# A change to a kernel

A Trainium2 kernel in raw Bass. Each change is traced through the code before it is run; then its result is given, and at the end why.

## The inputs

From the reference program:

~~~python
kernel_name = 'mk_seq_preln_d1_jaxref_r8_1b1e2f'
_drawn_inputs = setup_inputs
def setup_inputs(seed: int=0):
    np.random.seed(seed)
    _w = jnp.asarray
    def _L0_attn_setup():
        import jax, jax.numpy as jnp
        import numpy as np
        B, T, D = (2, 256, 128)
        H = 16
        HD = D // H
        key = jax.random.key(seed)
        ks = jax.random.split(key, 6)
        s = D ** (-0.5)
        x = jax.random.normal(ks[0], (B, T, D), dtype=jnp.float32)
        Wq = jax.random.normal(ks[1], (D, D), dtype=jnp.float32) * s
        Wk = jax.random.normal(ks[2], (D, D), dtype=jnp.float32) * s
        Wv = jax.random.normal(ks[3], (D, D), dtype=jnp.float32) * s
        Wo = jax.random.normal(ks[4], (D, D), dtype=jnp.float32) * s
        bo = jnp.zeros((D,), dtype=jnp.float32)
        return {'x': x, 'Wq': Wq, 'Wk': Wk, 'Wv': Wv, 'Wo': Wo, 'bo': bo}
    _L0_attn_in = _L0_attn_setup()
    def _L0_ffn_setup():
        import jax, jax.numpy as jnp
        import numpy as np
        TEMPERATURE = 1.0
        TOPK = 2
        key = jax.random.key(seed)
        ks = jax.random.split(key, 6)
        S, B, H, F, E = (256, 4, 128, 512, 8)
        x = jax.random.normal(ks[0], (S, B, H), dtype=jnp.float32)
        gate_w = jax.random.normal(ks[1], (E, H), dtype=jnp.float32) * (1.0 / np.sqrt(H))
        w1 = jax.random.normal(ks[2], (E, H, F), dtype=jnp.float32) * (1.0 / np.sqrt(H))
        b1 = jnp.zeros((E, F), dtype=jnp.float32)
        w2 = jax.random.normal(ks[3], (E, F, H), dtype=jnp.float32) * (1.0 / np.sqrt(F))
        b2 = jnp.zeros((E, H), dtype=jnp.float32)
        return {'x': x, 'gate_w': gate_w, 'w1': w1, 'b1': b1, 'w2': w2, 'b2': b2}
    _L0_ffn_in = _L0_ffn_setup()
    _d = {'L0_attn_x': _L0_attn_in['x'], 'L0_attn_Wq': _L0_attn_in['Wq'], 'L0_attn_Wk': _L0_attn_in['Wk'], 'L0_attn_Wv': _L0_attn_in['Wv'], 'L0_attn_Wo': _L0_attn_in['Wo'], 'L0_attn_bo': _L0_attn_in['bo'], 'L0_ffn_gate_w': _L0_ffn_in['gate_w'], 'L0_ffn_w1': _L0_ffn_in['w1'], 'L0_ffn_b1': _L0_ffn_in['b1'], 'L0_ffn_w2': _L0_ffn_in['w2'], 'L0_ffn_b2': _L0_ffn_in['b2']}
    _x0 = _d['L0_attn_x']
    _d['L0_attn_x'] = jax.random.normal(jax.random.fold_in(jax.random.key(seed), 1), (8, 512, 128), dtype=_x0.dtype)
    del _x0
    return _d
def setup_inputs(seed=0):
    import zlib
    import numpy as np
    out = dict(_drawn_inputs(seed))
    spreads = {'L0_attn_bo': (0.0, 0.1), 'L0_ffn_b1': (0.0, 0.274), 'L0_ffn_b2': (0.0, 0.1)}
    factors = {}
    for name, (base, spread) in spreads.items():
        noise = np.random.default_rng([zlib.crc32(name.encode()), seed]).standard_normal(out[name].shape)
        drawn = base * np.exp(spread * noise) if base else spread * noise
        out[name] = jnp.asarray(drawn.astype(out[name].dtype))
    for name, factor in factors.items():
        out[name] = (out[name] * factor).astype(out[name].dtype)
    return out
~~~

## The kernel

This version passes the check below. Parts that the changes do not touch are left out, as marked.

~~~python
from contextlib import ExitStack
import concourse.bass as bass
from concourse import mybir
F32 = mybir.dt.float32
BF16 = mybir.dt.bfloat16
U32 = mybir.dt.uint32
I32 = mybir.dt.int32
ALU = mybir.AluOpType
ACT = mybir.ActivationFunctionType
AX_X = mybir.AxisListType.X
P = 128
BATCH, T, D = 8, 512, 128
HEADS = 16
HD = D // HEADS
CH = T // P
TILES = BATCH * CH
GROUPS = 4
# ... lines 18 to 28 stand in the diff
NEG = -3.0e38
E, F, TOPK = 8, 512, 2
FC = F // P
# ... lines 32 to 34 left out
FULL_BLOCKS = tuple(n * T // P for n in SORTED)
# ... lines 36 to 38 left out
NSLOTS = SLOT_ENDS[-1]
FIRST_SLOTS = -(-(KNOWN * T * TOPK - E * (P - 1)) // P)
SLOTS = (FIRST_SLOTS, NSLOTS - FIRST_SLOTS)
# ... lines 42 to 49 left out
ROUNDS = -(-NSLOTS // ROUND)
# ... lines 51 to 64 left out
def on_ring_of(tasks, bank):
    return len(range(bank, tasks, RING))
# ... lines 67 to 84 stand in the diff
PT_COLS = NPROB * T
NORMALISE = [(0, 9), (1, 2), (1, 4), (1, 6)]
KEY_BLOCKS = (0, 1, 3, 2)
def at_least(eng, sem, n):
    if not isinstance(n, int) or n > 0:
        eng.wait_ge(sem, n)
def score_turn(s, a):
    return (s * NSCORE + a) % RING, (s * NSCORE + a) // RING
# ... lines 93 to 95 left out
def layer(nc, x, wq, wk, wv, wo, bo, gate_w, w1, b1, w2, b2, out):
    with ExitStack() as ctx:
        def sb(name, shape, dt=F32):
            return ctx.enter_context(nc.sbuf_tensor(name, shape, dt))
        def ps(name, shape):
            return ctx.enter_context(nc.psum_tensor(name, shape, F32))
        def sem(name):
            return ctx.enter_context(nc.semaphore(name))
        def sems(name, n):
            return [sem(f"{name}{i}") for i in range(n)]
# ... lines 106 to 117 left out
        bo_b = sb("bo_b", [P, D])
        identf = sb("identf", [P, P])
# ... lines 120 to 126 stand in the diff
        qrest = sb("qrest", [P, 2, T])
        krest = sb("krest", [P, 2, T])
        pad_row = sb("pad_row", [P, XW])
# ... lines 130 to 142 stand in the diff
        attn = sb("attn", [P, CH, D])
        w1_sb = sb("w1_sb", [P, E, F])
# ... lines 145 to 161 left out
        base = cst[:, INT0[1]:INT0[2]]
# ... lines 163 to 171 left out
        lg = sb("lg", [P, TILES, E + 1])
        rmax, best2 = sb("rmax", [P, CH]), sb("best2", [P, CH])
# ... lines 174 to 180 stand in the diff
        need = sb("need", [P, E, CAP - 1])
        full, full_ends, full_gap, full0 = (sb(n, [P, E]) for n in ("full", "full_ends", "full_gap", "full0"))
# ... lines 183 to 186 left out
        fill = sb("fill", [P, E], I32)
# ... lines 188 to 201 left out
        y_t = Qs[:, :, :, :].rearrange("p g h t -> p (g h t)").bitcast(F32)[:, 0:Y_RING * D].rearrange("p (n d) -> p n d", n=Y_RING)
        yg = [v_all[:, :, :].rearrange("p t d -> p (t d)")[:, b * CH * TOPK * D:(b + 1) * CH * TOPK * D] for b in range(4)] \
            + [PT[:, b * CH * TOPK * D:(b + 1) * CH * TOPK * D] for b in range(4)]
# ... lines 205 to 212 stand in the diff
        psM = ps("psM", [P, 512])
        ps_v = [psO, psM]
        late = psS[:, 1, :]
        banks = [psT[:, 0, :], psT[:, 1, :], psT[:, 2, :], psS[:, 2, :]]
        xT_bank, q_bank, k_bank, v_bank = (
# ... lines 218 to 224 stand in the diff
        q_ready, q_first, q_rest, q_second, qsplit_done = (
            sem(n) for n in ("q_ready", "q_first", "q_rest", "q_second", "qsplit_done"))
        k_ready, k_first, k_rest, k_second, ksplit_done = (
            sem(n) for n in ("k_ready", "k_first", "k_rest", "k_second", "ksplit_done"))
        v_ready, v_copied = sem("v_ready"), sem("v_copied")
        q_stored, k_stored = sems("q_stored", 2), sems("k_stored", 2)
        xb_done = sem("xb_done")
        qk_loaded, shift_loaded = sems("qk_loaded", GROUPS), sems("shift_loaded", GROUPS)
        v_loaded = sem("v_loaded")
        scores_ready, scores_used = sems("scores_ready", RING), sems("scores_used", RING)
        shift_step, shift_split = sem("shift_step"), sems("shift_split", 2)
        shiftT_ready, shiftT_copied = sem("shiftT_ready"), sem("shiftT_copied")
        prob_ready, prob_done, masked = sems("prob_ready", RING), sems("prob_done", RING), sem("masked")
        pv_first, pv_done = sem("pv_first"), sem("pv_done")
        heads_copied, headsT_ready, rsum_done, normed = (sem(n) for n in ("heads_copied", "headsT_ready", "rsum_done", "normed"))
        attnT_ready, attnT_copied, o_ready, x2_done = (sem(n) for n in ("attnT_ready", "attnT_copied", "o_ready", "x2_done"))
        out_done, pool_turn, sp_turn = sem("out_done"), sem("pool_turn"), sem("sp_turn")
        moe_in, turned_ready, turned_copied = sem("moe_in"), sem("turned_ready"), sem("turned_copied")
        x_score_step, x_scored, scored, scaled = (sem(n) for n in ("x_score_step", "x_scored", "scored", "scaled"))
        pads_set, xs_cleared, filled = sem("pads_set"), sem("xs_cleared"), sem("filled")
        roots_ready, stats_done, moments_done, guess_step, root_step = (
            sem(n) for n in ("roots_ready", "stats_done", "moments_done", "guess_step", "root_step"))
        best_step, second_step, place_step, full_step = (sem(n) for n in ("best_step", "second_step", "place_step", "full_step"))
        counts_kept, blocks_listed = sem("counts_kept"), sem("blocks_listed")
        iotas, sort_consts, tokens_set = sem("iotas"), sem("sort_consts"), sem("tokens_set")
        xn2_ready, xn2_last, logits_kept = sem("xn2_ready"), sem("xn2_last"), sem("logits_kept")
        picks_done, ranks_ready, ranks_kept, placed, routed, exp_done = (
            sem(n) for n in ("picks_done", "ranks_ready", "ranks_kept", "placed", "routed", "exp_done"))
        scattered, combined, best_added = sems("scattered", 2), sem("combined"), sem("best_added")
        results_loaded, tile_loaded = sems("results_loaded", BATCH - 1), sems("tile_loaded", CH)
        row_found, xs_loaded = sem("row_found"), sems("xs_loaded", ROUND)
# ... lines 256 to 273 stand in the diff
            for c in range(first, first + CH // 2):
                t = TILES - CH + c
                rows = token_y[t * P * TOPK:(t + 1) * P * TOPK, :].rearrange("(p k) d -> p (k d)", k=TOPK)
                eng.dma_start(yg[BATCH - 1][:, c, :, :].rearrange("p k d -> p (k d)"), rows).then_inc(tile_loaded[c], 16)
        def expert_reader(eng):
# ... lines 279 to 291 left out
        def _(sp):
            x_v = x.rearrange("b (c p) d -> b p c d", p=P)
            sp.dma_start(x_all[:, 0:CH, :], x_v[0]).then_inc(x_in[0], 16)
            for dst, src in ((wq_sb, wq), (wk_sb, wk), (wv_sb, wv)):
                sp.dma_start(dst[:, 0:D], src).then_inc(w_in, 16)
# ... lines 297 to 301 left out
            sp.dma_start(b1_rows[:, :], b1.rearrange("e (c p) -> (e c) p", p=P)).then_inc(gate_in, 16)
            sp.dma_start(b2_b[:, :], b2.rearrange("e d -> (e d)").partition_broadcast(P)).then_inc(moe_in, 16)
# ... lines 304 to 323 stand in the diff
                load_q(sp, 0, g)
                load_k(sp, 0, g)
            load_shift(0, 0)
            load_q(sp, 0, 3)
            load_k(sp, 0, 3)
# ... lines 329 to 376 left out
            def results_of(b, end):
                for n in range(Y_RING):
                    sp.wait_ge(y_scattered[n], on_ring(n, end) * 16)
                rows = token_y[b * CH * P * TOPK:(b + 1) * CH * P * TOPK, :].rearrange("(t p k) d -> p t (k d)", p=P, k=TOPK)
# ... lines 381 to 387 left out
            stored = 0
# ... lines 389 to 406 left out
        def _(pool):
            def own_wait():
                pool.sem_inc(pool_turn, 1)
# ... lines 410 to 432 stand in the diff
            pool.memset(tri[:, :], 0.0).then_inc(const_step, 1)
# ... lines 434 to 440 stand in the diff
            for i, (pattern, first) in enumerate([([[1, E]], -E), ([[CAP * P, E]], 0), ([[CAP, E]], 0),
                                                  ([[CAP * P, E], [P, CAP - 1]], 0), ([[1, SLOTS[1]]], 0)]):
                pool.iota(ints[:, INT0[i]:INT0[i + 1]], pattern=pattern, base=first, channel_multiplier=0).then_inc(iotas, 1)
            def third_k(b):
# ... lines 445 to 447 left out
                pool.tensor_tensor(kparts[:, u, 2, :], krest[:, u, :], kparts[:, u, 1, :], ALU.subtract).then_inc(ksplit_done, 1)
            def add_bias(b):
# ... lines 450 to 452 left out
                pool.tensor_tensor(xs, xs, bo_b[:, :].unsqueeze(1).to_broadcast([P, CH, D]), ALU.add).then_inc(xb_done, 1)
            def score_x(b):
# ... lines 455 to 461 left out
                pool.tensor_tensor(x_scores[:, tiles, :], v_all[:, tiles, D:D + E],
                                   std[:, tiles].unsqueeze(2).to_broadcast([P, CH, E]), ALU.mult).then_inc(x_score_step, 1)
                pool.wait_ge(x_score_step, b + 1)
                pool.tensor_tensor(x_scores[:, tiles, :], x_scores[:, tiles, :],
                                   gate_bo[:, :].unsqueeze(1).to_broadcast([P, CH, E]), ALU.add).then_inc(x_scored, 1)
            def load_v(b, g):
                own_wait()
                for c in range(CH):
                    last = pool.tensor_copy(Vs[:, g, c, :, 0:HD],
                                            v_all[:, b * CH + c, g * 32:(g + 1) * 32].rearrange("p (h d) -> p h d", d=HD))
                last.then_inc(v_loaded, 1)
            def mask(s, i):
# ... lines 474 to 480 stand in the diff
                                   pattern=[[0, GH], [1, P]], channel_multiplier=-1).then_inc(masked, 1)
            def split_shift(s, g):
                par = g % 2
                bank, turn = score_turn(s, NSCORE - 1)
# ... lines 485 to 499 stand in the diff
                pool.wait_ge(placed, b + 1)
# ... lines 501 to 504 left out
                pool.indirect_dma_start(
                    out=xs_dram, out_offset=bass.IndirectOffsetOnAxis(ap=place[:, b, k, c:c + 1], axis=0),
# ... lines 507 to 512 left out
            def step(b, g, first, last):
# ... lines 514 to 550 left out
                    score_x(b + AHEAD_QKV)
# ... lines 552 to 558 stand in the diff
            third_k(1)
# ... lines 560 to 575 left out
            for i in range(NSLOTS):
# ... lines 577 to 579 left out
                if i in SCATTERS:
# ... lines 581 to 592 stand in the diff
            def copy_xn(b, bank):
                act.wait_ge(xT_ready, b + 1)
                at_least(act, k_ready, b - 1 if b < AHEAD_QKV else b)
                act.activation(xnT[:, min(b, 1), :], bank, ACT.Copy).then_inc(xT_copied, 1)
            def first_q(b, bank):
                act.wait_ge(q_ready, b + 1)
                at_least(act, q_stored[b % 2], b // 2 * Q_STORES)
                act.activation(qparts[:, b % 2, 0, :], bank, ACT.Copy, scale=SCALE).then_inc(q_first, 1)
            def second_q(b):
                act.wait_ge(q_rest, b + 1)
                act.activation(qparts[:, b % 2, 1, :], qrest[:, b % 2, :], ACT.Copy).then_inc(q_second, 1)
            def first_k(b, bank):
                act.wait_ge(k_ready, b + 1)
                at_least(act, k_stored[b % 2], b // 2 * K_STORES)
                act.activation(kparts[:, b % 2, 0, :], bank, ACT.Copy).then_inc(k_first, 1)
            def second_k(b):
                act.wait_ge(k_rest, b + 1)
                act.activation(kparts[:, b % 2, 1, :], krest[:, b % 2, :], ACT.Copy).then_inc(k_second, 1)
            def copy_v(b, bank):
                act.wait_ge(v_ready, b + 1)
                act.activation(v_all[:, b * CH:(b + 1) * CH, 0:D], bank.rearrange("p (c d) -> p c d", d=D), ACT.Copy)\
                    .then_inc(v_copied, 1)
            def copy_v_scores(b):
                act.wait_ge(v_ready, b + 1)
                for n, bank in enumerate((psO, psM)):
                    t0 = b * CH + n * CH // 2
                    last = act.activation(v_all[:, t0:t0 + CH // 2, :].rearrange("p c d -> p (c d)"),
                                          bank[:, 0:CH // 2 * (D + E)], ACT.Copy)
# ... lines 621 to 636 stand in the diff
            copy_xn(1, xT_bank[1])
            second_q(0)
            copy_v(0, v_bank[0])
# ... lines 640 to 648 stand in the diff
            act.activation(turned[:, :], psO[:, 0:TURNED], ACT.Copy).then_inc(turned_copied, 1)
            act.wait_ge(turned_ready, 2)
            act.activation(wv_sb[:, D:D + E], psO[:, TURNED:TURNED + E], ACT.Copy).then_inc(turned_copied, 1)
            root(2 * CH, TILES, 3)
            act.wait_ge(turned_ready, 3)
            act.activation(wo_sb[:, D:D + E], psO[:, TURNED + E:TURNED + 2 * E], ACT.Copy)
            act.activation(gate_bo[:, :], psO[:, TURNED + 2 * E:TURNED + 3 * E], ACT.Copy)
# ... lines 656 to 664 stand in the diff
                if n == 0:
                    at_least(act, pv_first, s)
                if n == GH:
                    at_least(act, pv_done, s)
                act.activation(PT[:, n * T:(n + 1) * T], psT[:, bank, :], ACT.Exp).then_inc(prob_done[bank], 1)
            def copy_heads(s, g):
                act.wait_ge(pv_done, s + 1)
                at_least(act, headsT_ready, s - 1)
                act.activation(Os[:, g % 2, :], psO[:, :], ACT.Copy).then_inc(heads_copied, 1)
# ... lines 674 to 680 stand in the diff
                act.wait_ge(attnT_ready, b + 1)
                at_least(act, o_ready, 2 * b)
                act.activation(xnT[:, 0, :], bank, ACT.Copy).then_inc(attnT_copied, 1)
            def normalise(b, c):
                t = b * CH + c
                act.wait_ge(roots_ready, b + 1)
                act.activation(xn2[:, t, 0:D], x_all[:, t, :], ACT.Identity, bias=offset2[:, t:t + 1],
# ... lines 688 to 732 left out
            def relu(i, e):
                act.wait_ge(h_ready, i + 1)
                at_least(act, y_ready, i - 1)
                for c in range(FC // 2):
                    last = act.activation(hT[:, i % 2, c * P:(c + 1) * P], banks[2 * (i % 2)][:, c * P:(c + 1) * P], ACT.Relu,
                                          bias=b1T[:, bass.ds(e * FC + c, 1)])
# ... lines 739 to 766 left out
        def _(pe):
# ... lines 768 to 781 left out
            def make_v_scores(b):
                for c in range(CH):
                    bank, c0 = (psO, psM)[c // 2], c % 2 * (D + E)
# ... lines 785 to 820 left out
            def scores(s, b, g, a):
                bank, turn = score_turn(s, a)
                at_least(pe, scores_used[bank], turn)
                if a == 0:
                    pe.wait_ge(qk_loaded[g], (b + 1) * QK_LOADS)
# ... lines 826 to 833 stand in the diff
            def probs(s, b, g, n):
# ... lines 835 to 844 stand in the diff
            def weigh(s, g, i):
                if s < STEPS - 1:
# ... lines 847 to 858 left out
                for h in range(GH):
                    c0 = PT_OF[i, h]
                    last = pe.matmul(psO[h * VW:(h + 1) * VW, i * P:T], Vs[:, g, i, h, :], PT[:, c0:c0 + cols],
# ... lines 862 to 866 left out
            def turn_shift(s, b, g):
# ... lines 868 to 874 stand in the diff
                at_least(pe, normed, s)
# ... lines 876 to 900 left out
            def step(b, g, first, last):
# ... lines 902 to 906 left out
                def sc(*tasks):
                    if more:
                        for a in tasks:
                            scores(*ahead, a)
# ... lines 911 to 943 left out
                sc(6)
                probs(s, b, g, 4)
                probs(s, b, g, 5)
                sc(7)
                probs(s, b, g, 6)
                sc(8)
                if g == 0 and not first:
                    turn_attention(b - 1, psM)
                if g == 0 and made < BATCH:
                    if first:
# ... lines 954 to 957 left out
                    make_v_scores(made)
                if g == (2 if last else 3) and not first:
                    pe.wait_ge(normed, s)
                    count_rows(b - 1, psO)
                sc(9)
                probs(s, b, g, 7)
                if not nxt:
                    weigh(s, g, KEY_BLOCKS[0])
                probs(s, b, g, 8)
                sc(10)
                probs(s, b, g, 9)
                if g == 0 and not first:
                    project(b - 1, 0, psM)
                    if made < BATCH:
                        pe.wait_ge(xT_copied, made + 1)
                    project(b - 1, 1, psO)
            for a in range(NSCORE):
                scores(0, 0, 0, a)
            for a in range(NSCORE):
# ... lines 977 to 986 stand in the diff
            for i in KEY_BLOCKS[1:]:
                weigh(STEPS - 1, GROUPS - 1, i)
            for bank in range(RING):
                pe.wait_ge(scores_used[bank], on_ring_of(STEPS * NSCORE, bank))
                pe.wait_ge(prob_done[bank], on_ring_of(STEPS * NPROB, bank))
            expert_of = expert_reader(pe)
            def turn_xs(i):
                pe.wait_ge(xs_loaded[i % ROUND], (i // ROUND + 1) * 16)
                at_least(pe, xsT_copied, i)
                pe.transpose(psS[:, 0, 0:P], xs_t[:, i % ROUND, 0:D], identf[:, :]).then_inc(xs_turned, 1)
            def expand(i):
# ... lines 998 to 1001 left out
                for c in range(FC):
                    bank, c0 = banks[2 * (i % 2) + c // (FC // 2)], c % (FC // 2) * P
# ... lines 1004 to 1043 left out
        def _(dve):
# ... lines 1045 to 1083 left out
            def rest_k(b, bank):
                dve.wait_ge(k_first, b + 1)
                at_least(dve, ksplit_done, b - 1)
                dve.tensor_tensor(krest[:, b % 2, :], bank, kparts[:, b % 2, 0, :], ALU.subtract).then_inc(k_rest, 1)
# ... lines 1088 to 1090 left out
            for c in range(CH):
# ... lines 1092 to 1099 stand in the diff
            for c in range(CH):
# ... lines 1101 to 1121 left out
            def maxima(s, b, g, a):
                par = g % 2
# ... lines 1124 to 1128 left out
                src = psS[:, bank, 0:(j + 1) * P * heads]
                if heads > 1:
                    src = src.rearrange("p (h n) -> p h n", h=heads)
# ... lines 1132 to 1136 left out
            def norm(s, b, g, bank):
# ... lines 1138 to 1143 left out
                dst = attn[:, :, g * 32:(g + 1) * 32].rearrange("p j (h d) -> p j h d", h=GH)
# ... lines 1145 to 1176 left out
            def refine_roots(b, n, part):
# ... lines 1178 to 1186 left out
                if part == 2:
                    dve.wait_ge(root_step, (b * 3 + n) * 3 + 2)
                    dst = rstd2[:, b * CH:(b + 1) * CH] if n == 2 else y
# ... lines 1190 to 1219 left out
            def second_expert(b, part):
# ... lines 1221 to 1227 left out
                if part == 1:
                    dve.tensor_reduce(second, rest[:, :, :], AX_X, ALU.max).then_inc(second_step, 1)
# ... lines 1230 to 1233 left out
                if part == 4:
                    dve.tensor_reduce(best2[:, :], rt[:, :, :], AX_X, ALU.min).then_inc(second_step, 1)
# ... lines 1236 to 1240 left out
            def positions(b, bank):
                first = base
                dve.wait_ge(ranks_ready, b + 1)
                link(dve.tensor_tensor(pos[:, :, :], bank[:, 0:CH * E].rearrange("p (c e) -> p c e", e=E), across(first), ALU.add))
                dve.tensor_tensor(first, bank[:, CH * E:(CH + 1) * E], first, ALU.add).then_inc(ranks_kept, 1)
                dve.wait_ge(ranks_kept, b + 1)
            def place_rows(b, part):
                if part == 0:
# ... lines 1249 to 1259 stand in the diff
                dve.tensor_copy(known[:, :], base).then_inc(counts_kept, 1)
            def choose(b):
# ... lines 1262 to 1273 left out
            def known_blocks(part):
# ... lines 1275 to 1279 left out
                if part == 1:
                    dve.tensor_reduce(full[:, :], need[:, :, 0:n], AX_X, ALU.add).then_inc(full_step, 1)
# ... lines 1282 to 1331 left out
            def last_experts(part):
                dst = expert[:, SLOTS[0]:NSLOTS]
# ... lines 1334 to 1351 left out
            def pack_experts(p, half):
                r0, r1 = (ROUNDS0 + (ROUNDS,))[p:p + 2]
# ... lines 1354 to 1367 left out
            def step(b, g, first, last):
# ... lines 1369 to 1374 left out
                for a in range(NSCORE):
# ... lines 1376 to 1381 left out
                    if g == 1 and not first and 1 <= a <= CH:
                        batch_stats(b - 1, a - 1)
                    if g == 1 and not first and a == 6:
                        keep_logits(b - 1)
                    if g == 2 and last:
                        if a == 1:
# ... lines 1388 to 1394 stand in the diff
                                known_blocks(part)
# ... lines 1396 to 1411 left out
                    if g == 2 and not first and not last:
                        if a == 0:
                            batch_moments(b - 1)
                        if 1 <= a < 4:
                            guess_roots(b - 1, a - 1)
                        if a in (4, 6, 7):
                            best_expert(b - 1, (4, 6, 7).index(a))
                        if a >= 8:
                            refine_roots(b - 1, 0, a - 8)
                        if a >= 9:
                            second_expert(b - 1, a - 9)
                    if g == 3 and not first and not last:
                        if a < 5:
                            second_expert(b - 1, a + 2)
                        if 6 <= a < 9:
                            refine_roots(b - 1, 1, a - 6)
# ... lines 1428 to 1434 stand in the diff
                        if a == 7:
# ... lines 1436 to 1454 left out
            def relu(i, e):
                dve.wait_ge(h_ready, i + 1)
                at_least(dve, y_ready, i - 1)
                for c in range(FC // 2, FC):
                    c0 = (c - FC // 2) * P
# ... lines 1460 to 1485 left out
            def tail(i):
# ... lines 1487 to 1508 left out
                if i == TAIL["positions"]:
# ... lines 1510 to 1516 stand in the diff
                    guess_roots(b, 0)
# ... lines 1518 to 1580 left out
~~~

## The check

Each version is built for the chip and then run in the instruction-level simulator with its race detector on. The run must end, and the outputs must be finite and agree with the reference within bounds. A version can fail by a data race, a semaphore race, a deadlock, NaN or inf, wrong values, a read of memory that it has not written, or a refusal by the build. The simulator fills memory that was never written with NaN and refuses most reads of bytes that still belong to an earlier tile.

## Change 1, to the kernel above

~~~diff
--- before.py
+++ after.py
@@ -18,11 +18,14 @@
 GH = HEADS // GROUPS
 STEPS = BATCH * GROUPS
 PARTS = 3
-PART_ROWS = (0, 64, 32)
-QK_ROWS = 96
-SHIFT0 = 96
+HALVES, HH = 2, GH // 2
+HALF = P // HALVES
+Q_PART = (0, 0, 0, 1, 1, 1, 2)
+K_PART = (0, 1, 2, 0, 1, 2, 0)
+PRODUCTS = len(Q_PART)
+QK_ROWS = PRODUCTS * HD
+ST_ROWS = QK_ROWS + PARTS
 SHIFTS = PARTS * GH
-ST_ROWS = SHIFT0 + SHIFTS
 VW = 32
 SCALE = float(HD) ** -0.5
 EPS = 1e-5
@@ -67,18 +70,19 @@
 def on_ring(n, end):
     return len(range(n, end, Y_RING))
 RING = 3
+TURNS = (0, 2, 1, 3)
 SCORE_TASKS = (
-    [[(3, h, 0)] for h in range(GH)]
-    + [[(2, h, 0)] for h in range(GH)]
-    + [[(0, h, h * P) for h in range(GH)]]
-    + [[(1, h, 0), (1, h + 1, 2 * P)] for h in range(0, GH, 2)]
+    [[(3, h, 0)] for h in TURNS]
+    + [[(2, h, 0)] for h in TURNS]
+    + [[(0, h, 0), (0, h + 1, P)] for h in range(0, GH, HH)]
+    + [[(1, h, 0), (1, h + 1, 2 * P)] for h in range(0, GH, HH)]
 )
 NSCORE = len(SCORE_TASKS)
 PE_MASKED = 3
 PROB_TASKS = (
-    [[(0, h, 0)] for h in range(GH)]
-    + [[(1, h, 0), (3, h, 3 * P)] for h in range(GH)]
-    + [[(2, h, 0), (2, h + 1, 2 * P)] for h in range(0, GH, 2)]
+    [[(0, h, 0)] for h in TURNS]
+    + [[(1, h, 0), (3, h, 3 * P)] for h in TURNS]
+    + [[(2, h, 0), (2, h + 1, 2 * P)] for h in range(0, GH, HH)]
 )
 NPROB = len(PROB_TASKS)
 PT_OF = {(i, h): n * T + c0 for n, task in enumerate(PROB_TASKS) for i, h, c0 in task}
@@ -120,7 +124,6 @@
         identb = sb("identb", [P, P], BF16)
         mask_row = sb("mask_row", [P, T], BF16)
         mask_qk = mask_row[:, T - P:]
-        own = sb("own", [P, GH], BF16)
         zeros, no_root = sb("zeros", [P, 1]), sb("no_root", [P, 1])
         xn = sb("xn", [P, 2, CH, D])
         xnT = sb("xnT", [P, 2, T])
@@ -130,13 +133,13 @@
         qparts = sb("qparts", [P, 2, PARTS, T], BF16)
         kparts = sb("kparts", [P, 2, PARTS, T], BF16)
         v_all = sb("v_all", [P, TILES, D + E])
-        Qs = sb("Qs", [P, GROUPS, GH, T], BF16)
-        Ks = sb("Ks", [P, GROUPS, GH, T], BF16)
+        Qs = sb("Qs", [P, GROUPS, HH, T], BF16)
+        Ks = sb("Ks", [P, GROUPS, HH, T], BF16)
         Vs = sb("Vs", [P, GROUPS, CH, GH, VW])
         PT = sb("PT", [P, PT_COLS])
         maxs = sb("maxs", [P, 2, CH, GH])
         mrest = sb("mrest", [P, 2, CH, GH])
-        mparts = sb("mparts", [P, 2, CH, PARTS, GH], BF16)
+        mparts = sb("mparts", [P, 2, CH, HALVES, PARTS, HH], BF16)
         shiftT = sb("shiftT", [SHIFTS, 2, T], BF16)
         Os = sb("Os", [P, 2, T])
         rsum = sb("rsum", [P, CH, GH])
@@ -174,7 +177,6 @@
         oh = sb("oh", [P, TOPK, CH, E])
         rest, rt, pos = (sb(n, [P, CH, E]) for n in ("rest", "rt", "pos"))
         prod = sb("prod", [P, TOPK, CH, E])
-        dstf = sb("dstf", [P, TOPK, CH])
         picks = sb("picks", [P, CH, E], BF16)
         place = sb("place", [P, BATCH, TOPK, CH], I32)
         wgt = sb("wgt", [P, TOPK, TILES])
@@ -205,8 +207,8 @@
         yg = [v.rearrange("p (t k d) -> p t k d", t=CH, k=TOPK) for v in yg]
         xs_dram = nc.dram_tensor("sorted_x", [(EMPTY + 1) * P, XW], F32, kind="Internal").ap()
         token_y = nc.dram_tensor("token_y", [YROWS, D], F32, kind="Internal").ap()
-        q_dram = nc.dram_tensor("q_parts", [BATCH, PARTS, GROUPS, HD * GH, T], BF16, kind="Internal").ap()
-        k_dram = nc.dram_tensor("k_parts", [BATCH, PARTS, GROUPS, HD * GH, T], BF16, kind="Internal").ap()
+        q_dram = nc.dram_tensor("q_parts", [BATCH, PRODUCTS, GROUPS * HALVES, HD * HH, T], BF16, kind="Internal").ap()
+        k_dram = nc.dram_tensor("k_parts", [BATCH, PRODUCTS, GROUPS * HALVES, HD * HH, T], BF16, kind="Internal").ap()
         psS = ps("psS", [P, RING, 512])
         psT = ps("psT", [P, RING, 512])
         psO = ps("psO", [P, 512])
@@ -218,7 +220,7 @@
             (psO[:, :], psT[:, 2, :]), (psT[:, 0, :], psO[:, :]), (psT[:, 1, :], psS[:, 2, :]), (psM[:, :], psS[:, 1, :]))
         x_in, w_in, wo_in, gate_in = sems("x_in", BATCH), sem("w_in"), sem("wo_in"), sem("gate_in")
         wperm, consts, const_step = sem("wperm"), sem("consts"), sem("const_step")
-        slots_set, rows_cleared, zeros_set = sem("slots_set"), sem("rows_cleared"), sem("zeros_set")
+        rows_set, zeros_set = sem("rows_set"), sem("zeros_set")
         ln = sem("ln")
         var_done, std_done = sem("var_done"), sem("std_done")
         xn_ready, xT_ready, xT_copied = sem("xn_ready"), sem("xT_ready"), sem("xT_copied")
@@ -256,18 +258,26 @@
         xs_turned, xsT_copied, w1_copied, h_ready, relu_act, relu_dve, y_ready, y_copied = (
             sem(n) for n in ("xs_turned", "xsT_copied", "w1_copied", "h_ready", "relu_act", "relu_dve", "y_ready", "y_copied"))
         y_scattered = sems("y_scattered", Y_RING)
-        QK_LOADS = 2 * PARTS * 16
-        Q_STORES, K_STORES = 16, 16
+        QK_LOADS = 2 * HALVES * 16
+        SHIFT_LOADS = HALVES * 16
+        Q_STORES, K_STORES = PARTS * 16, PARTS * 16
         TURNED = E + E * FC + 2 * P
-        def rows_of(dst, g, a):
-            return dst[PART_ROWS[a]:PART_ROWS[a] + HD * PARTS, g, :, :].rearrange("r h t -> r (h t)")
-        def load_k(eng, b, g, parts=range(PARTS)):
-            for a in parts:
-                eng.dma_start(rows_of(Ks, g, a), k_dram[b, a, g].rearrange("(d h) t -> d (h t)", h=GH).unsqueeze(1)
-                              .to_broadcast([HD, PARTS, GH * T])).then_inc(qk_loaded[g], 16)
+        def rows_of(dst, g, half, rows=QK_ROWS):
+            return dst[half * HALF:half * HALF + rows, g, :, :].rearrange("r h t -> r (h t)")
+        def load_k(eng, b, g, halves=range(HALVES)):
+            for half in halves:
+                eng.dma_start(rows_of(Ks, g, half), k_dram[b, :, g * HALVES + half].rearrange("n (d h) t -> n d (h t)", h=HH))\
+                    .then_inc(qk_loaded[g], 16)
         def load_q(eng, b, g):
-            for a in range(PARTS):
-                eng.dma_start(rows_of(Qs, g, a), q_dram[b, :, g].rearrange("i (d h) t -> d i (h t)", h=GH)).then_inc(qk_loaded[g], 16)
+            for half in range(HALVES):
+                eng.dma_start(rows_of(Qs, g, half), q_dram[b, :, g * HALVES + half].rearrange("n (d h) t -> n d (h t)", h=HH))\
+                    .then_inc(qk_loaded[g], 16)
+        def store_parts(eng, dram, parts, part_of, b, stored):
+            for i in range(PARTS):
+                places = [n for n in range(PRODUCTS) if part_of[n] == i]
+                first, apart = places[0], places[1] - places[0] if len(places) > 1 else 1
+                eng.dma_start(dram[b, first:places[-1] + 1:apart].rearrange("n c r t -> (c r) n t"),
+                              parts[:, b % 2, i, :].unsqueeze(1).to_broadcast([P, len(places), T])).then_inc(stored[b % 2], 16)
         def last_results(eng, first):
             for n in range(Y_RING):
                 eng.wait_ge(y_scattered[n], on_ring(n, NSLOTS) * 16)
@@ -304,20 +314,21 @@
             def store_q(b):
                 u = b % 2
                 sp.wait_ge(qsplit_done, b + 1)
-                sp.dma_start(q_dram[b].rearrange("i g r t -> (g r) i t"), qparts[:, u, :, :]).then_inc(q_stored[u], 16)
+                store_parts(sp, q_dram, qparts, Q_PART, b, q_stored)
             def store_k(b):
                 u = b % 2
                 sp.wait_ge(ksplit_done, b + 1)
-                sp.dma_start(k_dram[b].rearrange("i g r t -> (g r) i t"), kparts[:, u, :, :]).then_inc(k_stored[u], 16)
+                store_parts(sp, k_dram, kparts, K_PART, b, k_stored)
             def load_shift(s, g):
                 sp.wait_ge(shiftT_copied, s + 1)
-                sp.dma_start(Qs[SHIFT0:SHIFT0 + SHIFTS, g, :, :],
-                             shiftT[:, g % 2, :].unsqueeze(1).to_broadcast([SHIFTS, GH, T])).then_inc(shift_loaded[g], 16)
+                for half in range(HALVES):
+                    r0, r = half * HALF + QK_ROWS, half * PARTS * HH
+                    sp.dma_start(Qs[r0:r0 + PARTS, g, :, :], shiftT[r:r + PARTS * HH, g % 2, :]).then_inc(shift_loaded[g], 16)
             store_k(0)
             store_q(0)
-            sp.wait_ge(rows_cleared, 2 * GROUPS)
+            sp.wait_ge(rows_set, GROUPS)
             sp.wait_ge(k_stored[0], K_STORES)
-            load_k(sp, 0, 0, range(PARTS - 1))
+            load_k(sp, 0, 0, range(1))
             sp.wait_ge(q_stored[0], Q_STORES)
             load_q(sp, 0, 0)
             for g in (1, 2):
@@ -410,23 +421,17 @@
             pool.memset(identf[:, :], 0.0).then_inc(const_step, 1)
             pool.memset(identb[:, :], 0.0).then_inc(const_step, 1)
             pool.memset(mask_row[:, :], 0.0).then_inc(const_step, 1)
-            pool.memset(own[:, :], 0.0).then_inc(const_step, 1)
             pool.memset(center[:, :], -1.0 / D).then_inc(const_step, 1)
             pool.memset(zeros[:, :], 0.0).then_inc(zeros_set, 1)
-            pool.wait_ge(const_step, 5)
+            pool.wait_ge(const_step, 4)
             for m, one in ((identf, 1.0), (identb, 1.0), (center, 1.0 - 1.0 / D)):
                 pool.affine_select(out=m[:, :], in_=m[:, :], compare_op=ALU.not_equal, fill=one, base=0,
                                    pattern=[[-1, P]], channel_multiplier=1).then_inc(consts, 1)
             pool.affine_select(out=mask_qk[:, :], in_=mask_qk[:, :], compare_op=ALU.is_ge, fill=NEG, base=0,
                                pattern=[[-1, P]], channel_multiplier=1).then_inc(consts, 1)
-            for i in range(PARTS):
-                pool.affine_select(out=own[:, :], in_=own[:, :], compare_op=ALU.not_equal, fill=-1.0,
-                                   base=-(SHIFT0 + i * GH), pattern=[[-1, GH]], channel_multiplier=1)\
-                    .then_inc(const_step, 1)
-                pool.wait_ge(const_step, 6 + i)
             pool.wait_ge(xn_ready, 1)
             pool.memset(Vs[:, :, :, :, :], 0.0).then_inc(const_step, 1)
-            pool.wait_ge(const_step, 9)
+            pool.wait_ge(const_step, 5)
             pool.memset(Vs[:, :, :, :, HD:HD + 1], 1.0).then_inc(const_step, 1)
             pool.memset(gaps[:, LISTS * E - 1:], float(EMPTY)).then_inc(sort_consts, 1)
             pool.memset(pad_row[:, 0:D], 0.0).then_inc(pads_set, 1)
@@ -434,7 +439,7 @@
             pool.memset(expert[:, :], 0.0).then_inc(sort_consts, 1)
             pool.memset(onesb[:, :], 1.0).then_inc(sort_consts, 1)
             pool.memset(ones_e[:, :], 1.0).then_inc(sort_consts, 1)
-            pool.wait_ge(const_step, 11)
+            pool.wait_ge(const_step, 7)
             pool.affine_select(out=tri[:, :], in_=tri[:, :], compare_op=ALU.is_ge, fill=1.0, base=0,
                                pattern=[[-1, P]], channel_multiplier=1).then_inc(sort_consts, 1)
             pool.iota(token2i[:, :], pattern=[[P * TOPK, TILES + 1]], base=0, channel_multiplier=TOPK).then_inc(iotas, 1)
@@ -474,7 +479,8 @@
                 bank, turn = prob_turn(s, max(n for n, task in enumerate(PROB_TASKS) if i in [piece[0] for piece in task]))
                 pool.wait_ge(prob_done[bank], turn + 1)
                 own_wait()
-                c0, apart = PT_OF[i, 0], PT_OF[i, 1] - PT_OF[i, 0]
+                c0, c1 = sorted(PT_OF[i, h] for h in range(GH))[:2]
+                apart = c1 - c0
                 first = c0 // apart * apart
                 square = PT[:, first:first + GH * apart].rearrange("p (h n) -> p h n", h=GH)[:, :, c0 - first:c0 - first + P]
                 pool.affine_select(out=square, in_=square, compare_op=ALU.is_ge, fill=0.0, base=0,
@@ -485,15 +491,15 @@
                 pool.wait_ge(scores_used[bank], turn + 1)
                 at_least(pool, shiftT_ready, s - 1)
                 own_wait()
-                pool.tensor_copy(mparts[:, par, :, 0, :], maxs[:, par, :, :]).then_inc(shift_step, 1)
+                full, less = (v[:, par, :, :].rearrange("p c (a h) -> p c a h", h=HH) for v in (maxs, mrest))
+                pool.tensor_copy(mparts[:, par, :, :, 0, :], full).then_inc(shift_step, 1)
                 pool.wait_ge(shift_step, s * 3 + 1)
-                pool.tensor_tensor(mrest[:, par, :, :], maxs[:, par, :, :], mparts[:, par, :, 0, :], ALU.subtract)\
-                    .then_inc(shift_step, 1)
+                pool.tensor_tensor(less, full, mparts[:, par, :, :, 0, :], ALU.subtract).then_inc(shift_step, 1)
                 pool.wait_ge(shift_step, s * 3 + 2)
                 own_wait()
-                pool.tensor_copy(mparts[:, par, :, 1, :], mrest[:, par, :, :]).then_inc(shift_step, 1)
+                pool.tensor_copy(mparts[:, par, :, :, 1, :], less).then_inc(shift_step, 1)
                 pool.wait_ge(shift_step, s * 3 + 3)
-                pool.tensor_tensor(mparts[:, par, :, 2, :], mrest[:, par, :, :], mparts[:, par, :, 1, :], ALU.subtract)\
+                pool.tensor_tensor(mparts[:, par, :, :, 2, :], less, mparts[:, par, :, :, 1, :], ALU.subtract)\
                     .then_inc(shift_split[par], 1)
             def scatter(b, number):
                 c, k = number // TOPK, number % TOPK
@@ -552,7 +558,7 @@
                 if last and g == 3:
                     scatter(b - 1, 0)
             third_k(0)
-            pool.wait_ge(const_step, 10)
+            pool.wait_ge(const_step, 6)
             pool.wait_ge(v_copied, 1)
             for g in range(GROUPS):
                 load_v(0, g)
@@ -581,12 +587,9 @@
                     scatter(BATCH - 1, SCATTERS[i])
         @block.scalar
         def _(act):
-            def own_rows(g):
-                act.activation(Ks[96:128, g, :, :], own[96:128, :].unsqueeze(2).to_broadcast([32, GH, T]), ACT.Copy)\
-                    .then_inc(slots_set, 1)
-            def clear_rows(dst, g):
-                rows = dst[0:QK_ROWS, g, :, :].rearrange("p h t -> p (h t)").bitcast(F32)
-                act.activation(rows, zeros[0:QK_ROWS, 0:1].to_broadcast([QK_ROWS, GH * T // 2]), ACT.Copy).then_inc(rows_cleared, 1)
+            def set_rows(g):
+                rows = Ks[:, g, :, :].rearrange("p h t -> p (h t)")
+                act.activation(rows, zeros[:, 0:1].to_broadcast([P, HH * T]), ACT.Copy, bias=-1.0).then_inc(rows_set, 1)
             def root(t0, t1, n):
                 act.wait_ge(var_done, n)
                 act.activation(std[:, t0:t1], lnt[:, 3, t0:t1], ACT.Sqrt).then_inc(std_done, 1)
@@ -621,16 +624,11 @@
                 last.then_inc(v_copied, 1)
             act.wait_ge(zeros_set, 1)
             act.activation(no_root[:, :], zeros[:, 0:1], ACT.Sqrt)
-            for g in range(GROUPS - 1):
-                clear_rows(Qs, g)
+            for g in range(GROUPS):
+                set_rows(g)
             root(0, CH, 1)
-            clear_rows(Qs, GROUPS - 1)
-            for g in range(GROUPS // 2):
-                clear_rows(Ks, g)
             copy_xn(0, xT_bank[0])
             root(CH, 2 * CH, 2)
-            for g in range(GROUPS // 2, GROUPS):
-                clear_rows(Ks, g)
             first_k(0, k_bank[0])
             second_k(0)
             first_q(0, q_bank[0])
@@ -640,9 +638,9 @@
             first_q(1, q_bank[1])
             first_k(1, k_bank[1])
             second_q(1)
-            act.wait_ge(rows_cleared, 2 * GROUPS)
+            act.wait_ge(rows_set, GROUPS)
             act.wait_ge(k_stored[0], K_STORES)
-            load_k(act, 0, 0, range(PARTS - 1, PARTS))
+            load_k(act, 0, 0, range(1, HALVES))
             second_k(1)
             copy_v(1, v_bank[1])
             act.wait_ge(turned_ready, 1)
@@ -656,9 +654,6 @@
             act.activation(v_all[:, 0:AHEAD_QKV * CH, D:D + E],
                            psO[:, TURNED + 3 * E:TURNED + (3 + AHEAD_QKV * CH) * E].rearrange("p (t e) -> p t e", e=E), ACT.Copy)\
                 .then_inc(turned_copied, 1)
-            act.wait_ge(const_step, 8)
-            for g in range(GROUPS):
-                own_rows(g)
             def exps(s, n):
                 bank, turn = prob_turn(s, n)
                 act.wait_ge(prob_ready[bank], turn + 1)
@@ -674,7 +669,7 @@
             def copy_shift(s, b, g):
                 act.wait_ge(shiftT_ready, s + 1)
                 if b is not None:
-                    act.wait_ge(shift_loaded[(g + 2) % GROUPS], (b + 1) * 16)
+                    act.wait_ge(shift_loaded[(g + 2) % GROUPS], (b + 1) * SHIFT_LOADS)
                 act.activation(shiftT[:, g % 2, :], psM[0:SHIFTS, 0:T // 2].bitcast(BF16), ACT.Copy)\
                     .then_inc(shiftT_copied, 1)
             def copy_attention(b, bank):
@@ -826,8 +821,9 @@
                 for j, h, c0 in SCORE_TASKS[a]:
                     n = (j + 1) * P
                     alone = len(SCORE_TASKS[a]) == 1 and s >= PE_MASKED
-                    last = pe.matmul(psS[:, bank, c0:c0 + n], Qs[0:QK_ROWS, g, h, j * P:n], Ks[0:QK_ROWS, g, h, 0:n],
-                                     start=True, stop=alone)
+                    r0 = h // HH * HALF
+                    last = pe.matmul(psS[:, bank, c0:c0 + n], Qs[r0:r0 + QK_ROWS, g, h % HH, j * P:n],
+                                     Ks[r0:r0 + QK_ROWS, g, h % HH, 0:n], start=True, stop=alone)
                     if not alone:
                         last = pe.matmul(psS[:, bank, c0 + n - P:c0 + n], identb[:, :], mask_qk[:, :], start=False, stop=True)
                 last.then_inc(scores_ready[bank], 1)
@@ -835,10 +831,11 @@
                 bank, turn = prob_turn(s, n)
                 at_least(pe, prob_done[bank], turn)
                 if n == 0:
-                    pe.wait_ge(shift_loaded[g], (b + 1) * 16)
+                    pe.wait_ge(shift_loaded[g], (b + 1) * SHIFT_LOADS)
                 for i, h, c0 in PROB_TASKS[n]:
-                    last = pe.matmul(psT[:, bank, c0:c0 + T - i * P], Ks[0:ST_ROWS, g, h, i * P:(i + 1) * P],
-                                     Qs[0:ST_ROWS, g, h, i * P:T], start=True, stop=s < STEPS - 1)
+                    r0 = h // HH * HALF
+                    last = pe.matmul(psT[:, bank, c0:c0 + T - i * P], Ks[r0:r0 + ST_ROWS, g, h % HH, i * P:(i + 1) * P],
+                                     Qs[r0:r0 + ST_ROWS, g, h % HH, i * P:T], start=True, stop=s < STEPS - 1)
                     if s == STEPS - 1:
                         last = pe.matmul(psT[:, bank, c0:c0 + P], mask_qk[:, :], identb[:, :], start=False, stop=True)
                 last.then_inc(prob_ready[bank], 1)
@@ -868,7 +865,7 @@
                 pe.wait_ge(shift_split[g % 2], b * 2 + g // 2 + 1)
                 for j in range(CH):
                     last = pe.transpose(psM[0:SHIFTS, j * P // 2:(j + 1) * P // 2].bitcast(BF16),
-                                        mparts[:, g % 2, j, :, :].rearrange("p i h -> p (i h)"), identb[:, :])
+                                        mparts[:, g % 2, j, :, :, :].rearrange("p a i h -> p (a i h)"), identb[:, :])
                 last.then_inc(shiftT_ready, 1)
             def turn_heads(s, g, bank):
                 pe.wait_ge(heads_copied, s + 1)
@@ -977,10 +974,8 @@
                 scores(1, 0, 1, a)
                 if a == 2:
                     turn_shift(0, 0, 0)
-                if a == 5:
-                    pe.wait_ge(slots_set, GROUPS)
-                if a >= 8:
-                    probs(0, 0, 0, a - 8)
+                if a >= NSCORE - 3:
+                    probs(0, 0, 0, a - NSCORE + 3)
             for b in range(BATCH):
                 for g in range(GROUPS):
                     step(b, g, b == 0, b == BATCH - 1)
@@ -1092,8 +1087,8 @@
                 first_norm(0, c)
             dve.wait_ge(w_in, 3 * 16)
             for dst, src in ((wqp, wq_sb), (wkp, wk_sb)):
-                dve.tensor_copy(dst[:, :].rearrange("p (g d h) -> p g d h", g=GROUPS, h=GH),
-                                src[:, :].rearrange("p (g h d) -> p g d h", g=GROUPS, h=GH)).then_inc(wperm, 1)
+                dve.tensor_copy(dst[:, :].rearrange("p (c d h) -> p c d h", c=GROUPS * HALVES, h=HH),
+                                src[:, :].rearrange("p (c h d) -> p c d h", c=GROUPS * HALVES, h=HH)).then_inc(wperm, 1)
             link(x_stats(CH, 2 * CH))
             row_stats(CH, 2 * CH)
             invert(CH, 2 * CH, 2)
@@ -1249,11 +1244,8 @@
                     dve.tensor_tensor(prod[:, :, :, :], oh[:, :, :, :],
                                       pos[:, :, :].unsqueeze(1).to_broadcast([P, TOPK, CH, E]), ALU.mult).then_inc(place_step, 1)
                 if part == 1:
-                    dve.wait_ge(place_step, b * 2 + 1)
-                    dve.tensor_reduce(dstf[:, :, :], prod[:, :, :, :], AX_X, ALU.add).then_inc(place_step, 1)
-                if part == 2:
-                    dve.wait_ge(place_step, b * 2 + 2)
-                    dve.tensor_copy(place[:, b, :, :], dstf[:, :, :]).then_inc(placed, 1)
+                    dve.wait_ge(place_step, b + 1)
+                    dve.tensor_reduce(place[:, b, :, :], prod[:, :, :, :], AX_X, ALU.max).then_inc(placed, 1)
             def blocks_of(rows, n):
                 return dve.tensor_tensor(need[:, :, 0:n], wide(rows, n), starts[:, :, 0:n], ALU.is_gt)
             def keep_counts():
@@ -1388,7 +1380,7 @@
                             choose(b - 1)
                         if a == 6:
                             positions(b - 1, psO)
-                            for part in range(3):
+                            for part in range(2):
                                 place_rows(b - 1, part)
                         if a == 7:
                             for part in range(4):
@@ -1428,7 +1420,7 @@
                         if a == 9:
                             positions(b - 1, psO)
                     if g == 0 and b >= 2:
-                        if a < 3:
+                        if a < 2:
                             place_rows(b - 2, a)
                         if a in (3, 4, 6):
                             refine_roots(b - 2, 2, (3, 4, 6).index(a))
@@ -1510,7 +1502,7 @@
                     positions(b, late)
                     batch_stats(b, CH - 1)
                 if i == TAIL["place"]:
-                    for part in range(3):
+                    for part in range(2):
                         place_rows(b, part)
                 if i == TAIL["moments"]:
                     batch_moments(b)
~~~

### Trace

1. Hunks, in order.
 - Constants: HALVES=2, HH=2, HALF=64, PRODUCTS=7, QK_ROWS=56, ST_ROWS=59, SHIFTS=12.
 - Task tables: TURNS, SCORE_TASKS, PROB_TASKS, and so NSCORE, NPROB and PT_OF.
 - Buffers: `own` and `dstf` go; Qs and Ks halve; mparts is [P,2,CH,HALVES,PARTS,HH]; q_dram and k_dram hold 7 products by 8 chunks.
 - Semaphores: rows_set replaces slots_set and rows_cleared; QK_LOADS=64, SHIFT_LOADS=32, stores 48.
 - DMA helpers: rows_of, load_k, load_q, store_parts, load_shift.
 - Pool: const_step counts, mask stride, split_shift.
 - ACT: set_rows, load_k for the second half, copy_shift wait.
 - PE: row offset r0 in scores and probs, turn_shift view, prologue.
 - DVE: wqp/wkp permutation; place_rows has two parts.

2. Product storage. For Q_PART, part 0 has places 0,1,2, part 1 has 3,4,5, part 2 has 6. For K_PART, part 0 has 0,3,6 (slice 0:7:3), part 1 has 1,4, part 2 has 2,5. The pairs are 00,01,02,10,11,12,20, so two small products drop out. `"n c r t -> (c r) n t"` gives 8*16=128 partitions, matching `parts[:, b % 2, i, :]`. Three DMAs make 48, equal to Q_STORES. Two stores share a semaphore only toward a full total, which is what is waited for.

3. Channel order. The permutation `"p (c d h)"` with c=8, d=8, h=2 puts row c*16+d*2+h in head 2c+h. Group g half a is chunk 2g+a. A load fills n*8+d = 56 rows with h*T+t columns. The reader takes `h // HH * HALF` and `h % HH`. The layouts agree.

4. Load counts. SP loads K half 0 and both Q halves, ACT loads K half 1: 4*16=64=QK_LOADS for group 0. Both queues wait `rows_set, GROUPS`, and set_rows runs four times, so the -1 fill precedes the loads. Rows 56..58 of Ks then stay -1.

5. Are unfilled rows of Qs read? Scores read 56 rows, all loaded. Probs read 59; rows 56..58 come from load_shift, closed by `pe.wait_ge(shift_loaded[g], (b + 1) * SHIFT_LOADS)`. Rows 59..63 are not read.

6. Shift layout. The transpose view `"p a i h -> p (a i h)"` yields 12 rows; half a takes rows 6a..6a+5 in (i h) order, and the destination walks 3 partitions by 2 heads. They match. In copy_shift the wait became 32 per batch, equal to the two increments.

7. Row tiles. The PSUM page of the Trainium skill says writes from different row tiles into one bank and quadrant may collide. Does any task mix halves? Score pairs are (0,1) and (2,3), prob pairs (1,h),(3,h) or (2,h),(2,h+1): each stays in one half. Alternating heads use different banks of the ring. A bank is reused only after `scores_used` or `prob_done`. No mix is found.

8. Pool counts. Memsets of identf, identb, mask_row, center give 4; Vs zero 5; Vs ones 6; tri 7. The waits 4, 5, 6, 7 match. Removal of slots_set takes its only printed wait with it.

9. The mask stride. For i=0 the offsets are 0,1024,512,1536; sorted, apart=512. For i=2 they are 4096,4352,4608,4864, apart 256. For i=3 they start at 2432, first=2048. All four squares are hit.

10. place_rows. `tensor_reduce(place..., prod, ALU.max)` over one nonzero of E gives the position while positions are non-negative. place_step now rises once a batch, matched by `b + 1`. Callers use two parts everywhere printed.

11. Task counts. NPROB is 4+4+2=10 before and after, and PE issues probs up to 9. NSCORE before is 4+4+1+2=11. After, the j=0 line is a comprehension over h=0,2, two tasks, so NSCORE=4+4+2+2=12, indices 0..11. Who issues task 11?
 - PE prologue: `for a in range(NSCORE)` issues 0..11 for s=0 and for s=1.
 - PE step: printed calls are `sc(6)`, `sc(7)`, `sc(8)`, `sc(9)`, `sc(10)`; then `probs(s, b, g, 9)` and project. The diff touches nothing in this function. Its unprinted lines are unchanged, and an explicit `sc(11)` there would have indexed past an 11-entry table in the passing version. So no literal task 11 exists in a step.
 - DVE step: `for a in range(NSCORE)` now runs a=0..11.

12. Numbers for bank 2. score_turn gives (12s+a)%3, so bank 2 takes a=2,5,8,11, four per step. After the prologue scores_ready[2] is 8. For s=2, PE issues a=2,5,8 and it reaches 11. Task (2,11) is index 35, turn 11; its maxima needs scores_ready[2] of 12. The maxima's wait line is left out, but the printed convention in split_shift is `scores_used[bank], turn + 1` for the same NSCORE-1 task, also needing 12. For s=3, PE's a=2 is index 38, turn 12: `at_least(pe, scores_used[bank], turn)` needs 12, and only 11 score results have been produced in that bank. PE waits for DVE, DVE for the missing scores. Neither can proceed.

13. Could another source supply it? Only `last.then_inc(scores_ready[bank], 1)` in scores raises it among the printed lines. PE's final `on_ring_of(STEPS * NSCORE, bank)` uses 12 a step.

14. The DVE side tasks show the same stale count. At g==2, `if a >= 9: second_expert(b - 1, a - 9)` now also runs part 2 at a=11, and g==3 with a=0 runs part 2 again; `a >= 8` gives refine_roots part 3. Those arise only at b>=1, after the stall, which sits in batch 0.

15. Remaining: y_t now fits only if Y_RING*128 <= 2048 floats; Y_RING is unprinted, so this stays open. The set_rows write, SBUF bf16 from a broadcast fp32 zero with bias -1.0, is an ordinary ACT form.

16. Weighing. The layout work is consistent, but the score tasks grew from 11 to 12 while PE's step still issues 0..10. The missing task (2,11) stalls on every schedule, in batch 0, ahead of the duplicated second_expert. A build refusal over Y_RING is only possible. The forecast is a deadlock between PE and DVE on bank 2.

Verdict before the run: it deadlocks (chance of passing: 4 in 100).

### Result

The version deadlocked.

~~~text
DeadlockException: Deadlock detected!
simulate(): machine quiescent with 11 timeline(s) still parked — deadlock:
  Core 0: PE waits for DVE, DVE waits for PE.
  Core 0: PE is stuck at I-7473 (Matmult, kernel.py:825): scores_used2 (Sem153) is 11 and must be >= 12. DVE I-14221 (TensorReduce, kernel.py:1131) would add 1, but DVE is stuck at it; 116 more instructions would add to it.
  Core 0: DVE is stuck at I-14221 (TensorReduce, kernel.py:1131): scores_ready2 (Sem150) is 11 and must be >= 12. PE I-7473 (Matmult, kernel.py:825) would add 1, but PE is stuck at it; 86 more instructions would add to it.
  Core 0: SP is stuck at I-116 (DMACopy, kernel.py:326): shiftT_copied (Sem158) is 2 and must be >= 3. ACT I-3731 (Activation, kernel.py:673) would add 1, but comes 4 instructions after I-3724, where ACT is stuck; 29 more instructions would add to it.
  Core 0: ACT is stuck at I-3724 (Activation, kernel.py:664): pv_first (Sem166) is 0 and must be >= 1. PE I-7480 (Matmult, kernel.py:858) would add 1, but com
~~~

## Trying a fix

Steps 11 and 12 found it: PE at `scores_used2`, 11 of 12, and DVE at `scores_ready2`, 11 of 12, are that missing task. The two-task j=0 line can become one four-head task again, since PE's and DVE's steps are scheduled for eleven.

~~~diff
--- before.py
+++ after.py
@@ -75,5 +75,5 @@
     [[(3, h, 0)] for h in TURNS]
     + [[(2, h, 0)] for h in TURNS]
-    + [[(0, h, 0), (0, h + 1, P)] for h in range(0, GH, HH)]
+    + [[(0, h, h * P) for h in range(GH)]]
     + [[(1, h, 0), (1, h + 1, 2 * P)] for h in range(0, GH, HH)]
 )
~~~

`NSCORE` is 11 again, so `sc(10)` ends a step and the DVE branches at `a >= 8` and `a >= 9` regain their ranges. The j=0 task now mixes both halves in one bank, but a 128-row mask matmul stands between every two heads, because `alone` is false there. The new layout, counts and `ALU.max` placement have not yet run to the end, which is the main remaining risk. Chance of passing: 85 in 100.

The patched version failed with a data race.

~~~text
PsumBankConflict: PSUM bank conflict (core 0): PE WRITE(psS) and the earlier PE WRITE(psS) both use PSUM bank 2, partitions 0-31, and nothing orders them: the earlier instruction is PE instruction #54 and engine PE is only synchronized with PE instructions through #47. PSUM collision: two Tensor Engine matmuls from different row tiles (stationary operands at SBUF partitions 0 and 64, tiling mode 64x128) write the same PSUM bank quadrant (partitions 0-127 and 0-127) without ordering. The PE array runs different row tiles of one tiling mode concurrently; on trn2 this is NRT error 1004 (PSUM_COLLISION) at 4 or more fp32 columns per matmul and silently wrong sums at 1-2 columns. Order the two with a semaphore wait, or put them on different banks. (neuron-cc's scheduler fences such pairs, in a pass concourse does not run; Tile serializes the accesses to each PSUM bank.)
[cut]
~~~

### A second try, on top of the first

The first patch fell short. The run stops at a collision which that patch brought in, before it can show the deadlock cured. Both writers named are PE on `psS` bank 2, with operands at partitions 0 and 64. In the merged task, index 8 and so bank 2 at s=0, heads 0 and 1 take `r0` 0 and heads 2 and 3 take `r0` 64. The run shows that the mask matmuls between them do not count as an order: the earlier writer is PE #54, while PE is synchronized only through #47. A repair can wait on the lower half's last matmul before head 2 starts. PE issues this task once per step in step order, so a new semaphore reaches `s + 1`. A twelfth task would need slots in left-out schedule lines.

~~~diff
--- before.py
+++ after.py
@@ -221,5 +221,5 @@
         x_in, w_in, wo_in, gate_in = sems("x_in", BATCH), sem("w_in"), sem("wo_in"), sem("gate_in")
         wperm, consts, const_step = sem("wperm"), sem("consts"), sem("const_step")
-        rows_set, zeros_set = sem("rows_set"), sem("zeros_set")
+        rows_set, zeros_set, half_done = sem("rows_set"), sem("zeros_set"), sem("half_done")
         ln = sem("ln")
         var_done, std_done = sem("var_done"), sem("std_done")
@@ -820,4 +820,7 @@
                     pe.wait_ge(qk_loaded[g], (b + 1) * QK_LOADS)
                 for j, h, c0 in SCORE_TASKS[a]:
+                    if j == 0 and h == HH:
+                        last.then_inc(half_done, 1)
+                        pe.wait_ge(half_done, s + 1)
                     n = (j + 1) * P
                     alone = len(SCORE_TASKS[a]) == 1 and s >= PE_MASKED
~~~

The increment sits on head 1's mask matmul, which follows every lower-half write of the task, so the wait orders both halves. It cannot deadlock, because its only source is already issued on the same queue. The semaphore total returns to that of the passing kernel. Every other score or prob task stays in one half. Integer placement and the new shift layout are still unproved to the end of the run. Chance of passing: 82 in 100.

The patched version passed the check.

The run confirms that `half_done` removes the collision and eleven tasks the deadlock; it was not run on a chip, and no run tested a layout hunk alone. The patch cures both faults, giving up the two-task j=0 row and overlap between its halves. The second try is wrong that a twelfth task would need slots in left-out lines: `def sc(*tasks)`, `sc(10)` and DVE's `a >= 8` and `a >= 9` are printed, so an `sc(11)` and the upper bounds could be written there. Whether left-out lines would need a change as well is not shown.

## Why change 1 failed

The deciding rule comes from the code and the message: a wait needs as many increments as it counts, so a list of tasks written by hand must cover every task of the table. Before the change, eleven entries and a last call `sc(10)` agreed.

On a chip the same two waits would hold for ever, as the hang page's unsatisfiable semaphore waits describe (not run).

The first try uncovered a second rule, from the PSUM page of the Trainium skill and the message: writes from different row tiles of one tiling mode into one bank and quadrant need an order. One row range for all heads gave that before the change.

The trace in hindsight. The forecast was right. Step 11 decided it, and step 12 reached the exact pair and values. Its DVE wait was left out and inferred from `split_shift`; the message confirms it.

Step 7's question about mixed halves became the first try's fault once four heads shared a bank again. Its "No mix is found" holds for the halves but passed over the 128-row `identb` and `mask_qk` matmuls that follow 56- or 59-row ones into the same bank. The kernel before the change has full-row mask matmuls behind narrower ones too.

Step 14 named a real second fault, the surplus parts at a=11. The patched version removes it by returning to eleven tasks. Step 15's doubt about `Y_RING` is settled: the kernel built.

To carry over. When a change splits or merges entries of a task table, recount its length and compare it with every hand-written task number and every open-ended test such as `a >= 8`, on the issuing engine and on the consuming one. Before merging entries, check that one bank and quadrant does not then take writes from two row tiles of one tiling mode with no wait or explicit drain between them.
